# A change to a kernel

A Trainium2 kernel in raw Bass. Each change is traced through the code before it is run; then its result is given, and at the end why.

## The inputs

From the reference program:

~~~python
kernel_name = 'mk_adaln_d1_jaxref_r8_1c12f7'
~~~

The reference program's inputs, by name, type and shape:

~~~text
L0_attn_hidden_states: float32 [4, 512, 256]
L0_attn_Wq: float32 [2048, 256]
L0_attn_bq: float32 [2048]
L0_attn_Wk: float32 [2048, 256]
L0_attn_bk: float32 [2048]
L0_attn_Wv: float32 [2048, 256]
L0_attn_bv: float32 [2048]
L0_attn_Wo: float32 [256, 2048]
L0_attn_bo: float32 [256]
L0_ffn_W_fc: float32 [1024, 256]
L0_ffn_W_proj: float32 [256, 1024]
L0_c: float32 [4, 256]
L0_wmod: float32 [256, 1536]
~~~

## The kernel

This version passes the check below. Parts that the changes do not touch are left out, as marked.

~~~python
from contextlib import ExitStack
import numpy as np
import concourse.bass as bass
from concourse import mybir
F32 = mybir.dt.float32
F16 = mybir.dt.float16
BF16 = mybir.dt.bfloat16
ALU = mybir.AluOpType
ACT = mybir.ActivationFunctionType
AX_X = mybir.AxisListType.X
P = 128
B, S, D, H, HD, F = 4, 512, 256, 16, 128, 1024
INNER = H * HD
DC = D // P
FC = F // P
QT = S // P
J = 4
QUADS = H // J
GROUP = 64
HID = 3
NG = 2 * F * D // P // GROUP
W_SCALE = 16.0
WO_SCALE = 64.0
P_SCALE = 1024.0
CTX_UNSCALE = 1.0 / P_SCALE
OUT_UNSCALE = 1.0 / (W_SCALE * WO_SCALE)
LN_EPS = 1e-5
RMS_EPS = float(np.finfo(np.float32).eps)
MASKED = -1e30
SA, CA, GA, SB, CB, GB = range(6)
S_OFF = {3: 0, 2: 512, 0: 896, 1: 1024}
S_COLS = 1280
S_BANKS = [(3,), (2, 0), (1,)]
T_OFF = {0: 0, 1: 512, 3: 896, 2: 1024}
T_USES = [(0,), (1, 3), (2,)]
T_WIDTH = [512, 512, 256]
def adaln_block(nc, xT, wqkvT, bqkv, woT, bvT, bo, wfc, wproj, cT, wmod, rope, out):
    with ExitStack() as ctx:
        def sb(name, shape, dt):
            return ctx.enter_context(nc.sbuf_tensor(name, shape, dt))
        def sem(name):
            return ctx.enter_context(nc.semaphore(name))
        w_split = sb("w_split", [P, 2, 3, DC, INNER], F16)
# ... lines 44 to 49 left out
        stage_w = arena[:, 0:3072].rearrange("p (m c n) -> p m c n", m=3, c=DC)
# ... lines 51 to 68 left out
        wmod_sb = residual[:, :, :, :].rearrange("p k c n -> p (k c n)").rearrange("p (c n) -> p c n", c=DC)
# ... lines 70 to 88 left out
        c_sb = sb("c_sb", [P, DC * B], F32)
# ... lines 90 to 92 left out
        c_silu = sb("c_silu", [P, DC, B], F32)
        mod = sb("mod", [P, 6, DC, B], F32)
# ... lines 95 to 102 left out
        t_scale = sb("t_scale", [P, NG], BF16)
        t_thr = sb("t_thr", [P, NG], F32)
        def pbank(name, shape=(P, 512), dt=F32):
            return ctx.enter_context(nc.psum_tensor(name, list(shape), dt))
        qk_bank = [pbank("q_bank"), pbank("k_bank")]
        s_bank = pbank("s_bank", (P, 3, 512))
        s_flat = s_bank[:, :, :].rearrange("p a n -> p (a n)")
        t_bank = [pbank("t_bank0"), pbank("t_bank1")]
        ctx_bank = pbank("ctx_bank")
        x_loaded, c_loaded, wmod_loaded, rope_loaded, bias_loaded = map(
            sem, ("x_loaded", "c_loaded", "wmod_loaded", "rope_loaded", "bias_loaded"))
        w_loaded, wo_loaded, tern_loaded, xres_loaded, out_stored = map(
            sem, ("w_loaded", "wo_loaded", "tern_loaded", "xres_loaded", "out_stored"))
        consts, w_hi, w_lo, wo_hi, wo_lo, bias_scaled = map(
            sem, ("consts", "w_hi", "w_lo", "wo_hi", "wo_lo", "bias_scaled"))
        c_exped, silu_step, mod_psum, mod_ready, gate_step, bo_psum, gates_ready = map(
            sem, ("c_exped", "silu_step", "mod_psum", "mod_ready", "gate_step", "bo_psum", "gates_ready"))
        tern_step, tern_parts, tern_signed = map(sem, ("tern_step", "tern_parts", "tern_signed"))
        t_full, t_free = sem("t_full"), sem("t_free")
        q_psum, k_psum, q_swap, k_swap, q_cos, k_cos = map(
            sem, ("q_psum", "k_psum", "q_swap", "k_swap", "q_cos", "k_cos"))
        rope_sin, rope_done, qk_hi, q_lo, k_lo = map(sem, ("rope_sin", "rope_done", "qk_hi", "q_lo", "k_lo"))
# ... lines 125 to 135 left out
        LN_USES = 2
        TURNS = 4
        MS_USES = 2
        QUAD_USES = 3 * J + QT
        FIRST_USES = LN_USES + TURNS + QT
        LOOP_BASE = LN_USES + FIRST_USES + 2 * (QUAD_USES + LN_USES)
        BATCH_USES = QUADS * QUAD_USES + LN_USES + FC + MS_USES
        class Uses:
            def __init__(self, base):
                self.base, self.n = base, 0
            def next(self):
                self.n += 1
                return self.base + (self.n - 1), t_bank[(self.n - 1) % 2]
        class Norm:
            def __init__(self, L, b, x, to, shift, scale, slots=slots_b):
                self.L, self.b, self.x, self.to, self.shift, self.scale = L, b, x, to, shift, scale
                self.d, self.sq, self.sum, self.rs = slots[:, 0:2], slots[:, 2:4], slots[:, 4], slots[:, 5]
        def first_norm(b):
            return Norm(b, b, x_in, h_split[:, :, :, b * S:(b + 1) * S], SA, CA,
                        slots_b if b < 2 else residual[:, :, :, :].rearrange("p k c n -> p (k c) n"))
        def second_norm(b):
            return Norm(b + B, b, x_mid, h2_split, SB, CB)
        def schedule(eng, quad, out_product, norm_step, ffn):
            for q in range(3):
                quad(q, 0, q * J, q * J - J, Uses(LN_USES + (q > 0) * (FIRST_USES + (q - 1) * (QUAD_USES + LN_USES))),
                     norm=first_norm(q + 1), first=q == 0)
            with eng.Fori(0, B - 1) as b:
                u = b * BATCH_USES + LOOP_BASE
                g = b * QUADS + QUADS
                quad(g - 1, b, 3 * J, 2 * J, Uses(u))
                quad(g, b + 1, 0, H - J, Uses(u + QUAD_USES))
                out_product(b)
                quad(g + 1, b + 1, J, 0, Uses(u + 2 * QUAD_USES), norm=second_norm(b))
                ffn(b, Uses(u + (3 * QUAD_USES + LN_USES)))
                quad(g + 2, b + 1, 2 * J, J, Uses(u + (3 * QUAD_USES + LN_USES + FC + MS_USES)))
            b, g = B - 1, B * QUADS
            u = b * BATCH_USES + LOOP_BASE
            quad(g - 1, b, 3 * J, 2 * J, Uses(u))
            quad(g, B, 0, H - J, Uses(u + QUAD_USES), drain=True)
            out_product(b)
            uses = Uses(u + QUAD_USES + 3 * J)
            for step in range(J):
                norm_step(step, second_norm(b), uses)
            ffn(b, uses)
        def column(i):
            return slice(i, i + 1) if isinstance(i, int) else bass.ds(i, 1)
        def runs(first, drain, j):
            return not drain, not (first and j == 0) and not (drain and j > 0), \
                (not first or j >= 2) and not (drain and j >= 2), \
                (not first or j >= 3) and not (drain and j >= 3), not first
        @block.sync
        def _(sp):
            def load_x(b):
                if b > 0:
                    sp.wait_ge(ln_squared, DC * b)
                    sp.wait_ge(ln_summed, b)
                sp.dma_start(x_in[:, :, :], xT[:, :, b * S:(b + 1) * S].rearrange("c p n -> p c n")).then_inc(x_loaded, 16)
            def load_w(q):
                if q > 0:
                    sp.wait_ge(w_hi, 3 * q)
                    sp.wait_ge(w_lo, 3 * q)
                for m in range(3):
                    sp.dma_start(stage_w[:, m], wqkvT[m, :, :, q * 512:(q + 1) * 512].rearrange("c p n -> p c n"))\
                        .then_inc(w_loaded, 16)
            load_x(0)
            sp.dma_start(c_sb[:, :], cT).then_inc(c_loaded, 16)
            sp.dma_start(bias_raw[:, :, :], bqkv).then_inc(bias_loaded, 16)
            sp.dma_start(bias_v[:, :], bvT).then_inc(bias_loaded, 16)
            sp.dma_start(bias_o[:, :], bo).then_inc(bias_loaded, 16)
            sp.dma_start(wmod_sb, wmod.rearrange("c p n -> p c n")).then_inc(wmod_loaded, 16)
            load_w(0)
            sp.dma_start(cos_sin[:, :, :], rope).then_inc(rope_loaded, 16)
            sp.dma_start(stage_t[:, 0:NG // 2].rearrange("p (c g) n -> p c g n", c=FC), wfc.rearrange("(c p) (g n) -> p c g n", p=P, n=GROUP)).then_inc(tern_loaded, 16)
            sp.dma_start(stage_t[:, NG // 2:NG].rearrange("p (c g) n -> p c g n", c=DC), wproj.rearrange("(c p) (g n) -> p c g n", p=P, n=GROUP)).then_inc(tern_loaded, 16)
            load_x(1)
            for q in range(1, QUADS):
                load_w(q)
            sp.wait_ge(w_hi, 3 * QUADS)
            sp.wait_ge(w_lo, 3 * QUADS)
            sp.dma_start(stage_wo, woT.rearrange("h p n -> p h n")).then_inc(wo_loaded, 16)
            load_x(2)
            load_x(3)
            sp.wait_ge(ln_lo, DC * B)
            sp.wait_ge(mod_psum, 1)
            for b in range(B):
                sp.dma_start(x_res, xT[:, :, b * S:(b + 1) * S].rearrange("c p n -> p c n")).then_inc(xres_loaded, 16)
                sp.wait_ge(y_done, DC * b + DC)
                sp.dma_start(out[:, :, b * S:(b + 1) * S].rearrange("c p n -> p c n"), y_out).then_inc(out_stored, 16)
                sp.wait_ge(out_stored, 16 * (b + 1))
        @block.gpsimd
        def _(pool):
            for tile, value in ((ident, 0.0), (ident_b, 0.0), (mask, 0.0), (ones_d, 1.0 / D), (ones_f, 1.0 / F)):
                nc.gpsimd.memset(tile[:, :], value).then_inc(consts, 1)
            pool.wait_ge(consts, 5)
            for tile in (ident, ident_b):
                nc.gpsimd.affine_select(out=tile[:, :], in_=tile[:, :], compare_op=ALU.not_equal, fill=1.0, base=0,
                                        pattern=[[-1, P]], channel_multiplier=1).then_inc(consts, 1)
            nc.gpsimd.affine_select(out=mask[:, :], in_=mask[:, :], compare_op=ALU.is_ge, fill=MASKED, base=0,
                                    pattern=[[-1, P]], channel_multiplier=1).then_inc(consts, 1)
            def norm_step(step, norm, uses):
                if step == 0:
                    if norm.shift == SB:
                        pool.wait_ge(x_mid_done, norm.b * DC + DC)
                    else:
                        pool.wait_ge(x_loaded, 16 * (norm.L + 1))
                        if norm.L > 0:
                            pool.wait_ge(ln_lo, DC * norm.L)
                    nc.gpsimd.tensor_tensor(norm.sum, norm.x[:, 0], norm.x[:, 1], ALU.add).then_inc(ln_summed, 1)
                if step == 1:
                    pool.wait_ge(ln_squared, DC * (norm.L + 1))
                    nc.gpsimd.tensor_tensor(norm.sum, norm.sq[:, 0], norm.sq[:, 1], ALU.add).then_inc(ln_varsum, 1)
            def quad(g, b, h_lead, h_lag, uses, norm=None, first=False, drain=False):
                for j in range(J):
                    n = g * J + j
# ... lines 250 to 263 left out
                    if split:
                        o = (j + 1) % 2
                        pool.wait_ge(qk_hi, n * 2 - 1)
                        nc.gpsimd.tensor_tensor(q_split[:, o, 1], rotated[:, o, 0], q_split[:, o, 0],
                                                ALU.subtract).then_inc(q_lo, 1)
                    if first and j == 1:
                        pool.wait_ge(tern_parts, 3)
                        pool.wait_ge(tern_step, 3)
                        nc.gpsimd.tensor_tensor(tern_sign, tern_sign, t_scale[:, :].unsqueeze(2).to_broadcast([P, NG, GROUP]),
                                                ALU.mult).then_inc(tern_signed, 1)
            def out_product(b):
                pass
            def ffn(b, uses):
                for c in range(1, FC):
# ... lines 278 to 280 left out
                    nc.gpsimd.tensor_tensor(ffn_acc, ffn_acc if c > 1 else ffn_sq[:, 0], ffn_sq[:, c % 2],
                                            ALU.add).then_inc(f_summed, 1)
                pool.wait_ge(f_rrms, b + 1)
                for m, evacuated in enumerate((y_out_act, y_out_dve)):
                    pool.wait_ge(evacuated, b + 1)
                    nc.gpsimd.tensor_tensor(y_out[:, m], y_out[:, m], ffn_rr, ALU.mult).then_inc(y_scaled, 1)
                for m in range(DC):
                    pool.wait_ge(y_scaled, b * DC + (m + 1))
                    nc.gpsimd.tensor_tensor(y_out[:, m], y_out[:, m], x_mid[:, m], ALU.add).then_inc(y_done, 1)
            for step in range(2):
                norm_step(step, first_norm(0), None)
            pool.wait_ge(rope_loaded, 16)
            schedule(pool, quad, out_product, norm_step, ffn)
        @block.scalar
        def _(act):
            def split_w(q):
                act.wait_ge(w_loaded, 48 * (q + 1))
                for m in range(3):
                    nc.scalar.activation(w_split[:, 0, m, :, q * 512:(q + 1) * 512], stage_w[:, m], ACT.Copy,
                                         scale=W_SCALE).then_inc(w_hi, 1)
            def inverse_root(x, log_done, done, count):
                nc.scalar.activation(x, x, ACT.Ln).then_inc(log_done, 1)
                act.wait_ge(log_done, count + 1)
                nc.scalar.activation(x, x, ACT.Exp, scale=-0.5).then_inc(done, 1)
            def norm_step(step, norm, uses):
                if step == 0:
                    u, _ = uses.next()
                    act.wait_ge(t_free, u + 1)
                    for c in range(DC):
                        nc.scalar.activation(norm.sq[:, c], norm.d[:, c], ACT.Square).then_inc(ln_squared, 1)
                if step == 1:
                    u, _ = uses.next()
                    act.wait_ge(t_free, u + 1)
                    inverse_root(norm.rs, ln_log, ln_rstd, norm.L)
                if step == 2:
                    for c in range(DC):
                        act.wait_ge(ln_mod, norm.L * DC + (c + 1))
                        nc.scalar.activation(norm.to[:, 0, c], norm.d[:, c], ACT.Copy).then_inc(ln_hi, 1)
            def swap_halves(n, i, psum_done, done, h, fresh):
                half = HD // 2
                act.wait_ge(psum_done, n + 1)
                if not fresh:
                    act.wait_ge(rope_done, n * 2 + (i - 1))
                nc.scalar.activation(swapped[0:half, i], qk_bank[i][half:HD, :], ACT.Identity,
                                     bias=bias_qk[half:HD, i, column(h)])
                nc.scalar.activation(swapped[half:HD, i], qk_bank[i][0:half, :], ACT.Identity,
                                     bias=bias_qk[0:half, i, column(h)]).then_inc(done, 1)
            def ctx_high(n, h):
                act.wait_ge(ctx_psum, n - 3)
                nc.scalar.activation(ctx_split[:, 0, h], ctx_bank[:, :], ACT.Copy, scale=CTX_UNSCALE).then_inc(ctx_hi, 1)
            def quad(g, b, h_lead, h_lag, uses, norm=None, first=False, drain=False):
                for j in range(J):
                    n = g * J + j
                    project, split, score, _, value = runs(first, drain, j)
                    for use, w in enumerate(T_WIDTH):
                        if value:
                            u, bank = uses.next()
                            act.wait_ge(t_full, u + 1)
                            nc.scalar.activation(pT_split[:, 0, 512 * use:512 * use + w], bank[:, 0:w],
                                                 ACT.Copy).then_inc(pT_hi, 1)
                        if use == 0 and value and j > 0:
                            ctx_high(n - 1, h_lag + j - 1)
# ... lines 343 to 346 left out
                    if split:
# ... lines 348 to 350 left out
                        for i, to in enumerate((q_split, k_split)):
                            act.wait_ge(rope_done, n * 2 + (i - 1))
                            nc.scalar.activation(to[:, o, 0], rotated[:, o, i], ACT.Copy).then_inc(qk_hi, 1)
                    if norm:
                        norm_step(j, norm, uses)
                    if score:
                        for bank, tiles in enumerate(S_BANKS):
                            act.wait_ge(max_done, n * 3 + (bank - 5))
                            for qt in tiles:
                                o, w = S_OFF[qt], P * (qt + 1)
                                nc.scalar.activation(prob[:, j % 2, o:o + w], s_flat[:, o:o + w], ACT.Exp,
                                                     bias=neg_max[:, j % 2, qt:qt + 1],
                                                     accum_out=row_sum[:, j % 2, qt:qt + 1]).then_inc(exp_done, 1)
                    if first and j < QUADS - 1:
                        split_w(j + 1)
                    if first and j == 0:
                        act.wait_ge(tern_loaded, 32)
                        nc.scalar.activation(tern_wb, stage_t, ACT.Copy).then_inc(tern_parts, 1)
                        act.wait_ge(mod_psum, 1)
                        act.wait_ge(tern_parts, 1)
                        nc.scalar.activation(tern_abs, tern_wb, ACT.Abs).then_inc(tern_parts, 1)
                        nc.scalar.activation(tern_sign, tern_wb, ACT.Sign).then_inc(tern_parts, 1)
                    if first and j == B - 1:
                        act.wait_ge(tern_step, 6)
                        act.wait_ge(wo_loaded, 16)
                        nc.scalar.activation(wo_split[:, 0], stage_wo, ACT.Copy, scale=WO_SCALE).then_inc(wo_hi, 1)
                        for _ in range(TURNS):
                            uses.next()
                for tt in range(QT):
                    if project:
                        u, bank = uses.next()
                        act.wait_ge(t_full, u + 1)
                        nc.scalar.activation(v_split[:, 0, tt], bank[:, :], ACT.Copy).then_inc(v_hi, 1)
                    if value and tt == 0:
                        ctx_high(n, h_lag + J - 1)
            def out_product(b):
                act.wait_ge(gates_ready, 1)
                act.wait_ge(xres_loaded, b * 16 + 16)
                for m in range(DC):
                    nc.scalar.activation(x_res[:, m], x_res[:, m], ACT.Identity,
                                         bias=gate_bo[:, m, column(b)]).then_inc(res_biased, 1)
            def ffn(b, uses):
                for c in range(FC):
# ... lines 394 to 399 left out
                    if c >= HID:
                        act.wait_ge(y_chunk, b * FC + (c - HID + 1))
                    nc.scalar.activation(hid_split[:, c % HID, 0], ffn_h[:, c % 2], ACT.Copy).then_inc(f_hi, 1)
                    if c >= 2:
                        act.wait_ge(f_summed, b * (FC - 1) + max(c - 2, 1))
                    nc.scalar.activation(ffn_sq[:, c % 2], ffn_h[:, c % 2], ACT.Square).then_inc(f_squared, 1)
                act.wait_ge(y_chunk, b * FC + FC)
                nc.scalar.activation(y_out[:, 0], qk_bank[0][:, :], ACT.Copy,
                                     scale=gate[:, 1, 0, column(b)]).then_inc(y_out_act, 1)
                for _ in range(MS_USES):
                    u, _ = uses.next()
                act.wait_ge(t_free, u + 1)
                inverse_root(ffn_rr, f_log, f_rrms, b)
            nc.scalar.preload_act_table_set("natural_log_exp_and_others")
            act.wait_ge(c_loaded, 16)
            nc.scalar.activation(c_exp[:, :], c_sb[:, :], ACT.Exp, scale=-1.0).then_inc(c_exped, 1)
            split_w(0)
            uses = Uses(0)
            for step in range(J):
                norm_step(step, first_norm(0), uses)
            act.wait_ge(bias_scaled, 1)
            schedule(act, quad, out_product, norm_step, ffn)
        @block.vector
        def _(dve):
            def split_w(q):
                dve.wait_ge(w_loaded, 48 * (q + 1))
                for m in range(3):
                    dve.wait_ge(w_hi, 3 * q + m + 1)
                    nc.vector.scalar_tensor_tensor(out=w_split[:, 1, m, :, q * 512:(q + 1) * 512], in0=stage_w[:, m],
                                                   scalar=W_SCALE, in1=w_split[:, 0, m, :, q * 512:(q + 1) * 512],
                                                   op0=ALU.mult, op1=ALU.subtract).then_inc(w_lo, 1)
            def norm_step(step, norm, uses):
                x, L = norm.x, norm.L
                if step == 0:
                    u, bank = uses.next()
                    dve.wait_ge(t_full, u + 1)
                    nc.vector.tensor_tensor(norm.d[:, 0], x[:, 0], bank[:, :], ALU.subtract)
                    nc.vector.tensor_tensor(norm.d[:, 1], x[:, 1], bank[:, :], ALU.subtract).then_inc(t_free, 1)
                if step == 1:
                    u, bank = uses.next()
                    dve.wait_ge(t_full, u + 1)
                    nc.vector.tensor_scalar(norm.rs, bank[:, :], LN_EPS, None, ALU.add).then_inc(t_free, 1)
                if step == 2:
                    dve.wait_ge(ln_rstd, L + 1)
                    for c in range(DC):
                        nc.vector.tensor_tensor(norm.d[:, c], norm.d[:, c], norm.rs, ALU.mult).then_inc(ln_norm, 1)
                    for c in range(DC):
                        dve.wait_ge(ln_norm, L * DC + (c + 1))
                        nc.vector.tensor_scalar(norm.d[:, c], norm.d[:, c], mod[:, norm.scale, c, column(norm.b)],
                                                mod[:, norm.shift, c, column(norm.b)], ALU.mult, ALU.add).then_inc(ln_mod, 1)
                if step == 3:
                    for c in range(DC):
                        dve.wait_ge(ln_hi, L * DC + (c + 1))
                        nc.vector.tensor_tensor(norm.to[:, 1, c], norm.d[:, c], norm.to[:, 0, c],
                                                ALU.subtract).then_inc(ln_lo, 1)
            def times_cos(n, i, swap_done, done, h, fresh):
                dve.wait_ge(swap_done, n + 1)
                if not fresh:
                    dve.wait_ge(rope_done, n * 2 + (i - 1))
                nc.vector.scalar_tensor_tensor(out=turned[:, i], in0=qk_bank[i][:, :], scalar=bias_qk[:, i, column(h)],
                                               in1=cos_sin[:, 0], op0=ALU.add, op1=ALU.mult).then_inc(done, 1)
            def scale_probs(n, slot):
                dve.wait_ge(exp_done, n * 4 - 8)
                nc.vector.reciprocal(row_rcp[:, slot], row_sum[:, slot]).then_inc(rcp_done, 1)
                dve.wait_ge(rcp_done, n - 2)
                for qt in (3, 2, 0, 1):
                    o, w = S_OFF[qt], P * (qt + 1)
                    last = nc.vector.tensor_scalar(prob[:, slot, o:o + w], prob[:, slot, o:o + w],
                                                   row_rcp[:, slot, qt:qt + 1], P_SCALE, ALU.mult, ALU.mult)
                last.then_inc(prob_done, 1)
            def ctx_low(n, h):
                dve.wait_ge(ctx_hi, n - 3)
                nc.vector.scalar_tensor_tensor(out=ctx_split[:, 1, h], in0=ctx_bank[:, :], scalar=CTX_UNSCALE,
                                               in1=ctx_split[:, 0, h], op0=ALU.mult, op1=ALU.subtract).then_inc(ctx_free, 1)
            def quad(g, b, h_lead, h_lag, uses, norm=None, first=False, drain=False):
                for j in range(J):
                    n = g * J + j
                    project, split, score, normalise, value = runs(first, drain, j)
                    for use, w in enumerate(T_WIDTH):
                        if value:
# ... lines 480 to 482 left out
                            nc.vector.tensor_tensor(pT_split[:, 1, cols], bank[:, 0:w], pT_split[:, 0, cols],
                                                    ALU.subtract).then_inc(t_free, 1)
                        if use == 0 and normalise:
                            scale_probs(n, 1 - j % 2)
# ... lines 487 to 492 left out
                    for bank, tiles in enumerate(S_BANKS):
                        if score:
                            dve.wait_ge(s_psum, n * 3 + (bank - 5))
                            for qt in tiles:
                                o, w = S_OFF[qt], P * (qt + 1)
                                last = nc.vector.tensor_reduce(neg_max[:, j % 2, qt:qt + 1], s_flat[:, o:o + w], AX_X,
                                                               ALU.max, negate=True)
                            last.then_inc(max_done, 1)
                    if split:
                        o = (j + 1) % 2
                        dve.wait_ge(qk_hi, n * 2)
                        nc.vector.tensor_tensor(k_split[:, o, 1], rotated[:, o, 1], k_split[:, o, 0],
                                                ALU.subtract).then_inc(k_lo, 1)
                    if project:
                        times_cos(n, 1, k_swap, k_cos, h_lead + j, first and j == 0)
                    if first and j < QUADS - 1:
                        split_w(j + 1)
                    if first and j == 1:
                        ternary_masks()
                    if first and j == 2:
                        ternary_products()
                    if first and j == B - 1:
                        dve.wait_ge(wo_hi, 1)
                        nc.vector.scalar_tensor_tensor(out=wo_split[:, 1], in0=stage_wo, scalar=WO_SCALE, in1=wo_split[:, 0],
                                                       op0=ALU.mult, op1=ALU.subtract).then_inc(wo_lo, 1)
                        make_gates()
                        move_ternary(uses)
                for tt in range(QT):
                    if project:
                        _, bank = uses.next()
                        dve.wait_ge(v_hi, g * QT + (tt + 1))
                        nc.vector.tensor_tensor(v_split[:, 1, tt], bank[:, :], v_split[:, 0, tt],
                                                ALU.subtract).then_inc(t_free, 1)
                    if value and tt == 0:
                        ctx_low(n, h_lag + J - 1)
            def make_gates():
                flat = [mod[:, k].rearrange("p c b -> p (c b)") for k in (GA, GB)]
                for i in range(2):
                    nc.vector.tensor_scalar(gate_sign[:, i], flat[i], 0.0, 2.0, ALU.is_ge, ALU.mult).then_inc(gate_step, 1)
                    nc.vector.tensor_scalar(gate_mag[:, i], flat[i], -1.0, None, ALU.mult).then_inc(gate_step, 1)
                dve.wait_ge(gate_step, 4)
                for i in range(2):
                    nc.vector.tensor_tensor(gate_mag[:, i], gate_mag[:, i], flat[i], ALU.max).then_inc(gate_step, 1)
                dve.wait_ge(gate_step, 6)
                for i in range(2):
                    nc.vector.tensor_scalar(gate_mag[:, i], gate_mag[:, i], 0.25, None, ALU.max).then_inc(gate_step, 1)
                dve.wait_ge(bo_psum, 1)
                nc.vector.tensor_tensor(bo_eff[:, :], ctx_bank[:, 96:96 + DC], bias_o[:, :], ALU.add).then_inc(ctx_free, 1)
                dve.wait_ge(ctx_free, 1)
                dve.wait_ge(gate_step, 8)
                for i in range(2):
                    nc.vector.scalar_tensor_tensor(out=gate[:, i].rearrange("p c b -> p (c b)"), in0=gate_sign[:, i],
                                                   scalar=-1.0, in1=gate_mag[:, i], op0=ALU.add, op1=ALU.mult)\
                        .then_inc(gate_step, 1)
                dve.wait_ge(gate_step, 10)
                for m in range(DC):
                    nc.vector.tensor_scalar(gate_bo[:, m], gate[:, 0, m], bo_eff[:, m:m + 1], None, ALU.mult)\
                        .then_inc(gate_step, 1)
                dve.wait_ge(gate_step, 12)
                nc.vector.tensor_scalar(gate[:, 0], gate[:, 0], OUT_UNSCALE, None, ALU.mult).then_inc(gates_ready, 1)
            def wide(x):
                return x[:, :].unsqueeze(2).to_broadcast([P, NG, GROUP])
            def ternary_masks():
                dve.wait_ge(tern_parts, 2)
                nc.vector.tensor_reduce(t_sum[:, :], tern_abs, AX_X, ALU.add).then_inc(tern_step, 1)
                dve.wait_ge(tern_step, 1)
                nc.vector.tensor_scalar(t_mean[:, :], t_sum[:, :], 1.0 / GROUP, None, ALU.mult).then_inc(tern_step, 1)
                dve.wait_ge(tern_step, 2)
                nc.vector.tensor_scalar(t_scale[:, :], t_mean[:, :], 1e-8, None, ALU.max).then_inc(tern_step, 1)
                dve.wait_ge(tern_step, 3)
                nc.vector.tensor_scalar(t_thr[:, :], t_scale[:, :], 0.5 + 2.0 ** -9, None, ALU.mult).then_inc(tern_step, 1)
                dve.wait_ge(tern_step, 4)
                dve.wait_ge(tern_parts, 3)
                nc.vector.tensor_tensor(tern_mask, tern_abs, wide(t_thr), ALU.is_gt).then_inc(tern_step, 1)
            def ternary_products():
                dve.wait_ge(tern_step, 5)
                dve.wait_ge(tern_signed, 1)
                nc.vector.tensor_tensor(tern_q, tern_mask, tern_sign, ALU.mult).then_inc(tern_step, 1)
            def move_ternary(uses):
                for turn in range(TURNS):
                    u, bank = uses.next()
                    dve.wait_ge(t_full, u + 1)
                    dst = w1T[:, turn] if turn < DC else w2T[:, (turn - DC) * FC // 2:(turn - DC + 1) * FC // 2]\
                        .rearrange("p c n -> p (c n)")
                    nc.vector.tensor_copy(dst, bank[:, :].bitcast(BF16)).then_inc(t_free, 1)
            def out_product(b):
                for m in range(DC):
                    dve.wait_ge(wo_psum, b * DC + (m + 1))
                    dve.wait_ge(res_biased, b * DC + (m + 1))
                    nc.vector.scalar_tensor_tensor(out=x_mid[:, m], in0=qk_bank[m][:, :], scalar=gate[:, 0, m, column(b)],
                                                   in1=x_res[:, m], op0=ALU.mult, op1=ALU.add).then_inc(x_mid_done, 1)
            def ffn(b, uses):
                for c in range(FC + 1):
                    if c < FC:
                        u, bank = uses.next()
                        dve.wait_ge(t_full, u + 1)
                        if c >= 2:
                            dve.wait_ge(f_relu2, b * FC + (c - 1))
                        nc.vector.tensor_scalar(ffn_relu[:, c % 2], bank[:, :], 0.0, None, ALU.max).then_inc(t_free, 1)
                    if c > 0:
                        dve.wait_ge(f_hi, b * FC + c)
                        nc.vector.tensor_tensor(hid_split[:, (c - 1) % HID, 1], ffn_h[:, (c - 1) % 2],
                                                hid_split[:, (c - 1) % HID, 0], ALU.subtract).then_inc(f_lo, 1)
                dve.wait_ge(y_chunk, b * FC + FC)
                nc.vector.tensor_scalar(y_out[:, 1], qk_bank[1][:, :], gate[:, 1, 1, column(b)], None,
                                        ALU.mult).then_inc(y_out_dve, 1)
                half = S // MS_USES
                for part in range(MS_USES):
                    u, bank = uses.next()
                    dve.wait_ge(t_full, u + 1)
                    nc.vector.tensor_scalar(ffn_rr[:, part * half:(part + 1) * half], bank[:, 0:half], RMS_EPS, None,
                                            ALU.add).then_inc(t_free, 1)
            dve.wait_ge(c_exped, 1)
            nc.vector.tensor_scalar(c_den[:, :], c_exp[:, :], 1.0, None, ALU.add).then_inc(silu_step, 1)
            dve.wait_ge(silu_step, 1)
            nc.vector.reciprocal(c_rcp[:, :], c_den[:, :]).then_inc(silu_step, 1)
            dve.wait_ge(silu_step, 2)
            nc.vector.tensor_tensor(c_silu[:, :, :].rearrange("p c b -> p (c b)"), c_sb[:, :], c_rcp[:, :],
                                    ALU.mult).then_inc(silu_step, 1)
            dve.wait_ge(bias_loaded, 48)
            nc.vector.tensor_scalar(bias_qk[:, :, :], bias_raw[:, :, :], W_SCALE, None, ALU.mult).then_inc(bias_scaled, 1)
            dve.wait_ge(mod_psum, 1)
            for k in range(6):
                nc.vector.tensor_scalar(mod[:, k].rearrange("p c b -> p (c b)"), ctx_bank[:, k * DC * B:(k + 1) * DC * B],
                                        1.0 if k in (CA, CB) else 0.0, None, ALU.add).then_inc(mod_ready, 1)
            dve.wait_ge(mod_ready, 6)
            split_w(0)
            uses = Uses(0)
            for step in range(J):
                norm_step(step, first_norm(0), uses)
            dve.wait_ge(rope_loaded, 16)
            dve.wait_ge(bias_scaled, 1)
            schedule(dve, quad, out_product, norm_step, ffn)
        @block.tensor
        def _(pe):
            def product(dst, parts, start=True, stop=True):
                for i, (lhsT, rhs) in enumerate(parts):
                    last = nc.tensor.matmul(dst, lhsT, rhs, start=start and i == 0, stop=stop and i == len(parts) - 1)
                return last
            def three(a, b):
                return [(a(0), b(0)), (a(0), b(1)), (a(1), b(0))]
            def norm_step(step, norm, uses):
                if step < 2:
                    u, bank = uses.next()
                    if not (isinstance(u, int) and u < 2):
                        pe.wait_ge(t_free, u - 1)
                    pe.wait_ge((ln_summed, ln_varsum)[step], norm.L + 1)
                    nc.tensor.matmul(bank[:, :], ones_d[:, :], norm.sum, start=True, stop=True).then_inc(t_full, 1)
            def project_head(n, i, b, h, done, free, fresh):
                if not fresh:
                    pe.wait_ge(free, n)
                parts = [p for c in range(DC) for p in three(
                    lambda t, c=c: w_split[:, t, i, c, bass.ds(h * HD, HD)],
                    lambda t, c=c: h_split[:, t, c, bass.ds(b * S, S)])]
                product(qk_bank[i][:, :], parts).then_inc(done, 1)
            def scores(n, j, fresh):
                pe.wait_ge(q_lo, n - 1)
                pe.wait_ge(k_lo, n - 1)
                for bank, tiles in enumerate(S_BANKS):
                    if not fresh:
                        pe.wait_ge(exp_done, n * 4 - 12 + (1, 3, 4)[bank])
                    for qt in tiles:
                        o, w = S_OFF[qt], P * (qt + 1)
                        product(s_flat[:, o:o + w], three(lambda t: q_split[:, j % 2, t, qt * P:(qt + 1) * P],
                                                          lambda t: k_split[:, j % 2, t, 0:w]), stop=False)
                        last = nc.tensor.matmul(s_flat[:, o + w - P:o + w], ident_b[:, :], mask[:, :], start=False, stop=True)
                    last.then_inc(s_psum, 1)
# ... lines 660 to 670 left out
            def apply_values(n, j, uses, fresh):
                pe.wait_ge(t_free, uses.base + uses.n)
                if not fresh:
                    pe.wait_ge(ctx_free, n - 3)
                for kt in range(QT):
                    w = (QT - kt) * P
                    parts = three(lambda t: v_split[:, t, kt, j * HD:(j + 1) * HD],
                                  lambda t: pT_split[:, t, T_OFF[kt]:T_OFF[kt] + w])
                    last = product(ctx_bank[:, kt * P:S], parts, start=kt == 0, stop=kt == QT - 1)
                last.then_inc(ctx_psum, 1)
            def project_values(b, h, uses, fresh):
                for tt in range(QT):
                    u, bank = uses.next()
                    pe.wait_ge(t_free, u - 1)
                    parts = [p for c in range(DC) for p in three(
                        lambda t, c=c: h_split[:, t, c, bass.ds(b * S + tt * P, P)],
                        lambda t, c=c: w_split[:, t, 2, c, bass.ds(h * HD, J * HD)])]
                    product(bank[:, :], parts).then_inc(t_full, 1)
            def quad(g, b, h_lead, h_lag, uses, norm=None, first=False, drain=False):
                if not drain:
                    pe.wait_ge(ln_lo, (b + 1) * DC)
                if isinstance(g, int) and g < QUADS:
                    pe.wait_ge(w_lo, 3 * (g + 1))
                if norm and norm.shift == SB:
                    pe.wait_ge(x_mid_done, norm.b * DC + DC)
# ... lines 696 to 705 left out
                        project_head(n, 1, b, h_lead + j, k_psum, k_cos, first and j == 0)
                    if value:
                        turn_probs(n, j, 2, uses)
                    if norm:
                        norm_step(j, norm, uses)
                    if score:
                        scores(n, j, first and j == 2)
                    if value:
                        apply_values(n, j, uses, False)
                if first:
                    effective_bias()
                    turn_ternary(uses)
                if project:
                    project_values(b, h_lead, uses, first)
            def effective_bias():
                pe.wait_ge(wo_loaded, 16)
                pe.wait_ge(bias_loaded, 48)
                pe.wait_ge(mod_ready, 6)
                for m in range(DC):
                    last = product(ctx_bank[:, 96 + m:97 + m],
                                   [(stage_wo[:, h, m * P:(m + 1) * P], bias_v[:, h:h + 1]) for h in range(H)])
                last.then_inc(bo_psum, 1)
            def turn_ternary(uses):
                pe.wait_ge(tern_step, 6)
                w1 = tern_q[:, 0:NG // 2].rearrange("p g n -> p (g n)").rearrange("p (c d) -> p c d", c=FC)
                w2 = tern_q[:, NG // 2:NG].rearrange("p g n -> p (g n)").rearrange("p (m f) -> p m f", m=DC)
                for turn in range(TURNS):
                    u, bank = uses.next()
                    pe.wait_ge(t_free, u - 1)
                    to = bank[:, :].bitcast(BF16)
                    for k in range(8):
                        if turn < DC:
                            block_in = w1[:, k, turn * P:(turn + 1) * P]
                        else:
                            c, m = (turn - DC) * FC // 2 + k // DC, k % DC
                            block_in = w2[:, m, c * P:(c + 1) * P]
                        last = nc.tensor.transpose(to[:, k * P:(k + 1) * P], block_in, ident_b[:, :])
                    last.then_inc(t_full, 1)
            def out_product(b):
                heads = b * H + H
                pe.wait_ge(w_lo, 3 * QUADS)
                pe.wait_ge(wo_lo, 1)
                pe.wait_ge(ctx_free, heads + 1)
# ... lines 749 to 753 left out
                    def part(h, **ends):
                        return product(qk_bank[m][:, :], three(lambda t: wo_split[:, t, h, m * P:(m + 1) * P],
                                                               lambda t: ctx_split[:, t, h]), **ends)
# ... lines 757 to 760 left out
            def ffn(b, uses):
# ... lines 762 to 766 left out
                for c in range(FC + 2):
# ... lines 768 to 772 left out
                    if c >= 2:
                        pe.wait_ge(f_lo, b * FC + (c - 1))
                        for m in range(DC):
                            last = product(qk_bank[m][:, :], [(w2T[:, c - 2, m * P:(m + 1) * P], hid_split[:, (c - 2) % HID, t])
                                                              for t in range(2)], start=c == 2, stop=c == FC + 1)
                        last.then_inc(y_chunk, 1)
                pe.wait_ge(f_summed, b * (FC - 1) + (FC - 1))
                half = S // MS_USES
                for part in range(MS_USES):
                    u, bank = uses.next()
                    pe.wait_ge(t_free, u - 1)
                    nc.tensor.matmul(bank[:, 0:half], ones_f[:, :], ffn_acc[:, part * half:(part + 1) * half],
                                     start=True, stop=True).then_inc(t_full, 1)
                pe.wait_ge(y_out_act, b + 1)
                pe.wait_ge(y_out_dve, b + 1)
            pe.wait_ge(silu_step, 3)
            pe.wait_ge(wmod_loaded, 16)
            for k in range(6 * DC):
                last = product(ctx_bank[:, k * B:(k + 1) * B],
                               [(wmod_sb[:, c, k * P:(k + 1) * P], c_silu[:, c]) for c in range(DC)])
            last.then_inc(mod_psum, 1)
            pe.wait_ge(consts, 8)
            uses = Uses(0)
            for step in range(2):
                norm_step(step, first_norm(0), uses)
            schedule(pe, quad, out_product, norm_step, ffn)
def _rope_tables():
    d = np.arange(0, HD, 2, dtype=np.float32) / np.float32(HD)
    inv_freq = np.float32(1.0) / np.power(np.float32(10000.0), d)
    angle = (np.arange(S, dtype=np.float32)[:, None] * inv_freq[None, :]).astype(np.float64).T
    scale = float(HD) ** -0.25 / W_SCALE
    cos, sin = np.cos(angle) * scale, np.sin(angle) * scale
    table = np.stack([np.concatenate([cos, cos]), np.concatenate([-sin, sin])], 1)
    return np.ascontiguousarray(table.astype(np.float32))
def kernel(**inputs):
# ... lines 808 to 825 left out
    args = [nc.dram_tensor(k, v.shape, mybir.dt.from_np(v.dtype), kind="ExternalInput").ap() for k, v in arrays.items()]
    out = nc.dram_tensor("out_T", (DC, P, B * S), F32, kind="ExternalOutput").ap()
# ... lines 828 to 831 left out
~~~

## The check

Each version is built for the chip and then run in the instruction-level simulator with its race detector on. The run must end, and the outputs must be finite and agree with the reference within bounds. A version can fail by a data race, a semaphore race, a deadlock, NaN or inf, wrong values, a read of memory that it has not written, or a refusal by the build. The simulator fills memory that was never written with NaN and refuses most reads of bytes that still belong to an earlier tile. The race detector takes semaphore waits and drains, with what follows from them, as order. Queue order serves between TensorE's matmuls and transposes, except in the row-tile case below; on another engine it does not order a compute instruction's write after an earlier compute instruction's read, whatever the distance. It also counts as data races, when nothing orders them, two engines on one PSUM bank and 32-partition quadrant, reads included; two matmuls from different row tiles of one tiling mode into one bank and quadrant; and two Pool instructions in which different Q7 cores both read or both write the same 16 partitions, the cores being counted from each operand's start partition. A wait on an engine's compute instruction covers its earlier compute instructions. Most reads of SBUF or PSUM bytes last written under another tensor's name are refused, padding included.

## Change 1, to the kernel above

~~~diff
--- before.py
+++ after.py
@@ -197,14 +197,18 @@
                 for m in range(3):
                     sp.dma_start(stage_w[:, m], wqkvT[m, :, :, q * 512:(q + 1) * 512].rearrange("c p n -> p c n"))\
                         .then_inc(w_loaded, 16)
+            def load_wmod(first, kinds):
+                cols = slice(first * D, (first + kinds) * D)
+                sp.dma_start(wmod_sb[:, :, cols], wmod[:, :, cols].rearrange("c p n -> p c n")).then_inc(wmod_loaded, 16)
+            sp.dma_start(c_sb[:, :], cT).then_inc(c_loaded, 16)
             load_x(0)
-            sp.dma_start(c_sb[:, :], cT).then_inc(c_loaded, 16)
+            load_wmod(SA, 2)
+            load_w(0)
             sp.dma_start(bias_raw[:, :, :], bqkv).then_inc(bias_loaded, 16)
             sp.dma_start(bias_v[:, :], bvT).then_inc(bias_loaded, 16)
             sp.dma_start(bias_o[:, :], bo).then_inc(bias_loaded, 16)
-            sp.dma_start(wmod_sb, wmod.rearrange("c p n -> p c n")).then_inc(wmod_loaded, 16)
-            load_w(0)
             sp.dma_start(cos_sin[:, :, :], rope).then_inc(rope_loaded, 16)
+            load_wmod(GA, 4)
             sp.dma_start(stage_t[:, 0:NG // 2].rearrange("p (c g) n -> p c g n", c=FC), wfc.rearrange("(c p) (g n) -> p c g n", p=P, n=GROUP)).then_inc(tern_loaded, 16)
             sp.dma_start(stage_t[:, NG // 2:NG].rearrange("p (c g) n -> p c g n", c=DC), wproj.rearrange("(c p) (g n) -> p c g n", p=P, n=GROUP)).then_inc(tern_loaded, 16)
             load_x(1)
@@ -216,7 +220,7 @@
             load_x(2)
             load_x(3)
             sp.wait_ge(ln_lo, DC * B)
-            sp.wait_ge(mod_psum, 1)
+            sp.wait_ge(mod_psum, 2)
             for b in range(B):
                 sp.dma_start(x_res, xT[:, :, b * S:(b + 1) * S].rearrange("c p n -> p c n")).then_inc(xres_loaded, 16)
                 sp.wait_ge(y_done, DC * b + DC)
@@ -293,11 +297,10 @@
             schedule(pool, quad, out_product, norm_step, ffn)
         @block.scalar
         def _(act):
-            def split_w(q):
-                act.wait_ge(w_loaded, 48 * (q + 1))
-                for m in range(3):
-                    nc.scalar.activation(w_split[:, 0, m, :, q * 512:(q + 1) * 512], stage_w[:, m], ACT.Copy,
-                                         scale=W_SCALE).then_inc(w_hi, 1)
+            def split_w(q, m):
+                act.wait_ge(w_loaded, 48 * q + 16 * (m + 1))
+                nc.scalar.activation(w_split[:, 0, m, :, q * 512:(q + 1) * 512], stage_w[:, m], ACT.Copy,
+                                     scale=W_SCALE).then_inc(w_hi, 1)
             def inverse_root(x, log_done, done, count):
                 nc.scalar.activation(x, x, ACT.Ln).then_inc(log_done, 1)
                 act.wait_ge(log_done, count + 1)
@@ -362,11 +365,12 @@
                                                      bias=neg_max[:, j % 2, qt:qt + 1],
                                                      accum_out=row_sum[:, j % 2, qt:qt + 1]).then_inc(exp_done, 1)
                     if first and j < QUADS - 1:
-                        split_w(j + 1)
+                        for m in range(3):
+                            split_w(j + 1, m)
                     if first and j == 0:
                         act.wait_ge(tern_loaded, 32)
                         nc.scalar.activation(tern_wb, stage_t, ACT.Copy).then_inc(tern_parts, 1)
-                        act.wait_ge(mod_psum, 1)
+                        act.wait_ge(mod_psum, 2)
                         act.wait_ge(tern_parts, 1)
                         nc.scalar.activation(tern_abs, tern_wb, ACT.Abs).then_inc(tern_parts, 1)
                         nc.scalar.activation(tern_sign, tern_wb, ACT.Sign).then_inc(tern_parts, 1)
@@ -413,21 +417,19 @@
             nc.scalar.preload_act_table_set("natural_log_exp_and_others")
             act.wait_ge(c_loaded, 16)
             nc.scalar.activation(c_exp[:, :], c_sb[:, :], ACT.Exp, scale=-1.0).then_inc(c_exped, 1)
-            split_w(0)
             uses = Uses(0)
-            for step in range(J):
+            for step in range(3):
                 norm_step(step, first_norm(0), uses)
+                split_w(0, step)
             act.wait_ge(bias_scaled, 1)
             schedule(act, quad, out_product, norm_step, ffn)
         @block.vector
         def _(dve):
-            def split_w(q):
-                dve.wait_ge(w_loaded, 48 * (q + 1))
-                for m in range(3):
-                    dve.wait_ge(w_hi, 3 * q + m + 1)
-                    nc.vector.scalar_tensor_tensor(out=w_split[:, 1, m, :, q * 512:(q + 1) * 512], in0=stage_w[:, m],
-                                                   scalar=W_SCALE, in1=w_split[:, 0, m, :, q * 512:(q + 1) * 512],
-                                                   op0=ALU.mult, op1=ALU.subtract).then_inc(w_lo, 1)
+            def split_w(q, m):
+                dve.wait_ge(w_hi, 3 * q + m + 1)
+                nc.vector.scalar_tensor_tensor(out=w_split[:, 1, m, :, q * 512:(q + 1) * 512], in0=stage_w[:, m],
+                                               scalar=W_SCALE, in1=w_split[:, 0, m, :, q * 512:(q + 1) * 512],
+                                               op0=ALU.mult, op1=ALU.subtract).then_inc(w_lo, 1)
             def norm_step(step, norm, uses):
                 x, L = norm.x, norm.L
                 if step == 0:
@@ -441,6 +443,7 @@
                     nc.vector.tensor_scalar(norm.rs, bank[:, :], LN_EPS, None, ALU.add).then_inc(t_free, 1)
                 if step == 2:
                     dve.wait_ge(ln_rstd, L + 1)
+                    dve.wait_ge(mod_ready, 2 if norm.shift == SA else 6)
                     for c in range(DC):
                         nc.vector.tensor_tensor(norm.d[:, c], norm.d[:, c], norm.rs, ALU.mult).then_inc(ln_norm, 1)
                     for c in range(DC):
@@ -506,7 +509,10 @@
                     if project:
                         times_cos(n, 1, k_swap, k_cos, h_lead + j, first and j == 0)
                     if first and j < QUADS - 1:
-                        split_w(j + 1)
+                        for m in range(3):
+                            split_w(j + 1, m)
+                    if first and j == 0:
+                        take_mod(GA, 4, 2)
                     if first and j == 1:
                         ternary_masks()
                     if first and j == 2:
@@ -526,6 +532,7 @@
                     if value and tt == 0:
                         ctx_low(n, h_lag + J - 1)
             def make_gates():
+                dve.wait_ge(mod_ready, 6)
                 flat = [mod[:, k].rearrange("p c b -> p (c b)") for k in (GA, GB)]
                 for i in range(2):
                     nc.vector.tensor_scalar(gate_sign[:, i], flat[i], 0.0, 2.0, ALU.is_ge, ALU.mult).then_inc(gate_step, 1)
@@ -602,6 +609,11 @@
                     dve.wait_ge(t_full, u + 1)
                     nc.vector.tensor_scalar(ffn_rr[:, part * half:(part + 1) * half], bank[:, 0:half], RMS_EPS, None,
                                             ALU.add).then_inc(t_free, 1)
+            def take_mod(first, kinds, part):
+                dve.wait_ge(mod_psum, part)
+                for k in range(first, first + kinds):
+                    nc.vector.tensor_scalar(mod[:, k].rearrange("p c b -> p (c b)"), ctx_bank[:, k * DC * B:(k + 1) * DC * B],
+                                            1.0 if k in (CA, CB) else 0.0, None, ALU.add).then_inc(mod_ready, 1)
             dve.wait_ge(c_exped, 1)
             nc.vector.tensor_scalar(c_den[:, :], c_exp[:, :], 1.0, None, ALU.add).then_inc(silu_step, 1)
             dve.wait_ge(silu_step, 1)
@@ -609,17 +621,17 @@
             dve.wait_ge(silu_step, 2)
             nc.vector.tensor_tensor(c_silu[:, :, :].rearrange("p c b -> p (c b)"), c_sb[:, :], c_rcp[:, :],
                                     ALU.mult).then_inc(silu_step, 1)
+            uses = Uses(0)
+            norm_step(0, first_norm(0), uses)
+            take_mod(SA, 2, 1)
+            norm_step(1, first_norm(0), uses)
+            split_w(0, 0)
             dve.wait_ge(bias_loaded, 48)
             nc.vector.tensor_scalar(bias_qk[:, :, :], bias_raw[:, :, :], W_SCALE, None, ALU.mult).then_inc(bias_scaled, 1)
-            dve.wait_ge(mod_psum, 1)
-            for k in range(6):
-                nc.vector.tensor_scalar(mod[:, k].rearrange("p c b -> p (c b)"), ctx_bank[:, k * DC * B:(k + 1) * DC * B],
-                                        1.0 if k in (CA, CB) else 0.0, None, ALU.add).then_inc(mod_ready, 1)
-            dve.wait_ge(mod_ready, 6)
-            split_w(0)
-            uses = Uses(0)
-            for step in range(J):
-                norm_step(step, first_norm(0), uses)
+            norm_step(2, first_norm(0), uses)
+            split_w(0, 1)
+            norm_step(3, first_norm(0), uses)
+            split_w(0, 2)
             dve.wait_ge(rope_loaded, 16)
             dve.wait_ge(bias_scaled, 1)
             schedule(dve, quad, out_product, norm_step, ffn)
@@ -712,11 +724,20 @@
                         scores(n, j, first and j == 2)
                     if value:
                         apply_values(n, j, uses, False)
+                    if first and j == 0:
+                        pe.wait_ge(mod_ready, 2)
+                        modulations(GA, 4, 2)
                 if first:
                     effective_bias()
                     turn_ternary(uses)
                 if project:
                     project_values(b, h_lead, uses, first)
+            def modulations(first, kinds, part):
+                pe.wait_ge(wmod_loaded, 16 * part)
+                for k in range(first * DC, (first + kinds) * DC):
+                    last = product(ctx_bank[:, k * B:(k + 1) * B],
+                                   [(wmod_sb[:, c, k * P:(k + 1) * P], c_silu[:, c]) for c in range(DC)])
+                last.then_inc(mod_psum, 1)
             def effective_bias():
                 pe.wait_ge(wo_loaded, 16)
                 pe.wait_ge(bias_loaded, 48)
@@ -785,16 +806,12 @@
                                      start=True, stop=True).then_inc(t_full, 1)
                 pe.wait_ge(y_out_act, b + 1)
                 pe.wait_ge(y_out_dve, b + 1)
+            pe.wait_ge(consts, 8)
             pe.wait_ge(silu_step, 3)
-            pe.wait_ge(wmod_loaded, 16)
-            for k in range(6 * DC):
-                last = product(ctx_bank[:, k * B:(k + 1) * B],
-                               [(wmod_sb[:, c, k * P:(k + 1) * P], c_silu[:, c]) for c in range(DC)])
-            last.then_inc(mod_psum, 1)
-            pe.wait_ge(consts, 8)
             uses = Uses(0)
-            for step in range(2):
-                norm_step(step, first_norm(0), uses)
+            norm_step(0, first_norm(0), uses)
+            modulations(SA, 2, 1)
+            norm_step(1, first_norm(0), uses)
             schedule(pe, quad, out_product, norm_step, ffn)
 def _rope_tables():
     d = np.arange(0, HD, 2, dtype=np.float32) / np.float32(HD)
~~~

### Trace

1. Hunks in diff order.
 - SP: c load moves first; `load_wmod(SA, 2)`, `load_w(0)`, the biases and rope are issued, then `load_wmod(GA, 4)`; both wmod pieces increment `wmod_loaded`.
 - SP's later wait becomes `mod_psum` 2.
 - ACT `split_w(q, m)` waits `48 * q + 16 * (m + 1)` on `w_loaded`, in place of `48 * (q + 1)`.
 - ACT quad: loops over m; the wait before `tern_abs` becomes `mod_psum` 2.
 - ACT prologue: three norm steps interleaved with `split_w(0, step)`.
 - DVE `split_w(q, m)` drops its `w_loaded` wait.
 - DVE norm step 2 gains a `mod_ready` wait; quad gains `take_mod(GA, 4, 2)` at first, j=0; `make_gates` gains `mod_ready` 6.
 - DVE prologue: reordered, with `take_mod(SA, 2, 1)`.
 - PE: `modulations(SA, 2, 1)` between norm steps 0 and 1, and `modulations(GA, 4, 2)` after quad 0, j=0, behind `mod_ready` 2; bank is `ctx_bank`.

2. wmod columns. SA and CA are kinds 0 and 1, so columns 0:512 load first. GA is 2, and `load_wmod(GA, 4)` takes 512:1536. `modulations(SA, 2, 1)` runs k from 0 to 3, reading columns 0:512 and writing `ctx_bank` 0:16. `modulations(GA, 4, 2)` runs k from 4 to 11, reading 512:1536 and writing 16:48. All 12 products of the old loop remain. Shapes agree: a [P, 2, cols] destination against a source rearranged to the same shape.

3. `ctx_bank` reuse. Does PE write part 2 while DVE reads part 1? DVE makes two `mod_ready` increments after its reads of 0:8 and 8:16; PE has `pe.wait_ge(mod_ready, 2)`. Part 2's reader waits `mod_psum` 2, and `effective_bias` waits `mod_ready` 6 before writing columns 96:98. Each product is a two-matmul group finished before the next begins, so clearing the bank's bits with the start flag harms no open sum. `apply_values` is not run in first, since `value` is `not first`. The bank is safe.

4. Mod values. DVE norm step 2 reads `mod` kinds SA and CA after `mod_ready` 2. Second norms read SB and CB after 6, and gates after 6. The DVE read-after-write has its waits.

5. Deadlock in the prologue. PE norm 0 needs `ln_summed` 1 from Pool, which needs only `x_loaded`. DVE norm 0 then gives `t_free` 1; ACT squares to `ln_squared` 2; Pool gives `ln_varsum` 1. PE part 1 needs `wmod_loaded` 16 and then does norm 1. DVE takes part 1, then norm 1 gives `t_free` 2. DVE `split_w(0, 0)` needs `w_hi` 1, which ACT gives after its step 0. ACT inverts the root after `t_free` 2 and gives `w_hi` 2; its step 2 needs `ln_mod`, from DVE step 2, which needs only `ln_rstd` 1 and `mod_ready` 2. DVE `split_w(0, 1)` has `w_hi` 2. ACT gives `ln_hi` 2 and then `w_hi` 3; DVE step 3 and `split_w(0, 2)` follow. No cycle.

6. Deadlock in quad 0, j=0. ACT waits `mod_psum` 2 only after `split_w(1, m)`. PE reaches part 2 after `norm_step(0, first_norm(1))`, which needs `ln_summed` 2: Pool needs `x_loaded` 32 and `ln_lo` 2. SP's `load_x(1)` needs `ln_squared` 2 and `ln_summed` 1. PE then needs `wmod_loaded` 32, which is issued early without a wait. DVE's `split_w(1, m)` needs ACT's `w_hi` 4 to 6, which precede ACT's wait. It closes.

7. The wmod storage. `wmod_sb` covers `residual`, 3072 floats. Norms 2 and 3 put scratch there, first in quad 1. DVE's step 0 waits `t_full` from a PE matmul issued after part 2, and PE completes in order, so part 2's reads are finished. SP's `x_res` load waits `mod_psum` 2. Where `tern_wb` lies is left out, so nothing is claimed about it; `tern_abs` and `tern_sign` have the moved wait.

8. DVE `split_w` without its load wait. It reads `stage_w[:, m]` after `w_hi` reaches 3q+m+1, given by an ACT instruction that itself followed ACT's `w_loaded` wait. The chain carries the load's order only if ACT's wait truly means load m has landed.

9. ACT's wait by numbers, q=0. SP runs `for m in range(3)` with three `dma_start(...).then_inc(w_loaded, 16)` and nothing between them. ACT's m=0 waits 16, m=1 waits 32, m=2 waits 48. Can 16 be met otherwise than by load 0's full 16? The Trainium skill's page on DMA says each of the engines posts its own +1 as its share lands, that completion is not FIFO per issuing engine, and that two DMAs in flight sharing one semaphore can satisfy a wait before the earlier one landed. With 128 partitions each load uses 16 engines; 10 increments from load 0 and 6 from load 1 make 16 while part of `stage_w[:, 0]` is missing. The old wait, 48, needed all three. In the quad loop for q=1, waits of 64, 80 and 96 have the same hole, while 96 is exact because `load_w(2)` is held behind `w_hi` 6 and `w_lo` 6.

10. Does some other wait close it? For q=0, ACT's step 0 waits `t_free` 1, which follows `x_loaded` 16 and `c_loaded` 16, both on other semaphores and earlier DMAs. Nothing covers `w_loaded` of a single piece. The hole stays open.

11. `wmod_loaded` likewise. `load_wmod(GA, 4)` is issued with no wait after `load_wmod(SA, 2)`, and PE waits 16 for the first. Increments of the second can fill the count, so the 16 wait is ambiguous; the 32 wait is exact. By contrast `x_loaded` 16*(L+1) is sound: each later load waits for work that consumed the earlier one.

12. Weighing. The buffers, bank, values and wait cycles hold. Two semaphores have intermediate waits that increments of different in-flight DMAs can meet: `wmod_loaded` at 16 and `w_loaded` at 16 and 32. That is present on every schedule, as the loads are issued back to back. The unordered `stage_w` reads are its consequence, so a semaphore race is the forecast, with a data race the second candidate.

Verdict before the run: it fails with a semaphore race (chance of passing: 8 in 100).

### Result

The version failed with a semaphore race.

~~~text
SemaphoreRace: PE (I-4425) waits for semaphore $102 wmod_loaded >= 16, which can be met by SP (I-54) (incremented it to 16) and also by SP (I-62) (incremented it to 32): on hardware the wait may pass after either.
~~~

## Trying a fix

Step 11 found this fault: SP I-54 is `load_wmod(SA, 2)`, I-62 is `load_wmod(GA, 4)`, and PE I-4425 is the wait for 16 on `wmod_loaded` in `modulations(SA, 2, 1)`. Step 9 names the same slip on `w_loaded`. Separate semaphores for pieces in flight together mend both without delaying a load.

~~~diff
--- before.py
+++ after.py
@@ -120,4 +120,6 @@
         tern_step, tern_parts, tern_signed = map(sem, ("tern_step", "tern_parts", "tern_signed"))
         t_full, t_free = sem("t_full"), sem("t_free")
+        wmod_part = [wmod_loaded, sem("wmod_rest_loaded")]
+        w_part = [w_loaded, sem("wk_loaded"), sem("wv_loaded")]
         q_psum, k_psum, q_swap, k_swap, q_cos, k_cos = map(
             sem, ("q_psum", "k_psum", "q_swap", "k_swap", "q_cos", "k_cos"))
@@ -197,11 +199,11 @@
                 for m in range(3):
                     sp.dma_start(stage_w[:, m], wqkvT[m, :, :, q * 512:(q + 1) * 512].rearrange("c p n -> p c n"))\
-                        .then_inc(w_loaded, 16)
-            def load_wmod(first, kinds):
+                        .then_inc(w_part[m], 16)
+            def load_wmod(first, kinds, part):
                 cols = slice(first * D, (first + kinds) * D)
-                sp.dma_start(wmod_sb[:, :, cols], wmod[:, :, cols].rearrange("c p n -> p c n")).then_inc(wmod_loaded, 16)
+                sp.dma_start(wmod_sb[:, :, cols], wmod[:, :, cols].rearrange("c p n -> p c n")).then_inc(wmod_part[part - 1], 16)
             sp.dma_start(c_sb[:, :], cT).then_inc(c_loaded, 16)
             load_x(0)
-            load_wmod(SA, 2)
+            load_wmod(SA, 2, 1)
             load_w(0)
             sp.dma_start(bias_raw[:, :, :], bqkv).then_inc(bias_loaded, 16)
@@ -209,5 +211,5 @@
             sp.dma_start(bias_o[:, :], bo).then_inc(bias_loaded, 16)
             sp.dma_start(cos_sin[:, :, :], rope).then_inc(rope_loaded, 16)
-            load_wmod(GA, 4)
+            load_wmod(GA, 4, 2)
             sp.dma_start(stage_t[:, 0:NG // 2].rearrange("p (c g) n -> p c g n", c=FC), wfc.rearrange("(c p) (g n) -> p c g n", p=P, n=GROUP)).then_inc(tern_loaded, 16)
             sp.dma_start(stage_t[:, NG // 2:NG].rearrange("p (c g) n -> p c g n", c=DC), wproj.rearrange("(c p) (g n) -> p c g n", p=P, n=GROUP)).then_inc(tern_loaded, 16)
@@ -299,5 +301,5 @@
         def _(act):
             def split_w(q, m):
-                act.wait_ge(w_loaded, 48 * q + 16 * (m + 1))
+                act.wait_ge(w_part[m], 16 * (q + 1))
                 nc.scalar.activation(w_split[:, 0, m, :, q * 512:(q + 1) * 512], stage_w[:, m], ACT.Copy,
                                      scale=W_SCALE).then_inc(w_hi, 1)
@@ -734,5 +736,5 @@
                     project_values(b, h_lead, uses, first)
             def modulations(first, kinds, part):
-                pe.wait_ge(wmod_loaded, 16 * part)
+                pe.wait_ge(wmod_part[part - 1], 16)
                 for k in range(first * DC, (first + kinds) * DC):
                     last = product(ctx_bank[:, k * B:(k + 1) * B],
~~~

Each wmod semaphore now receives one load's 16. Each weight semaphore receives 16 per q, and the next q's load follows `w_hi` and `w_lo` at 3q, hence ACT's wait for the previous one. Every wait therefore names its own load. Three more semaphores should fit. The remaining risk is storage in left-out lines: an early user of bytes under `wmod_sb` might overlap part 2, which now runs later than the old product. A pass is likely. Chance of passing: 85 in 100.

The patched version passed the check.

The pass confirms that the split semaphores satisfy the check; the patched version was not run on a chip. No run tested the `w_part` hunks alone, so the run does not prove that half needed. The patch cures the fault and adds no wait: the DMAs stay in flight together and the split into pieces is kept. It costs three more semaphores. The forecast's risk of an overlap under `wmod_sb`, a guess at left-out lines, did not show.

## Why change 1 failed

The deciding rule is in the Trainium skill's DMA page: a DMA's 16 comes as single increments from engines that finish independently, so a count below the full total of the DMAs in flight together on one semaphore names none of them.

Before the change one wmod DMA made 16 exact, and ACT's `split_w` waited for `48 * (q + 1)`, a whole batch.

A chip could be harmed: the skill page reports stale data from this sharing on trn2. Here PE could multiply wmod columns that have not landed. This kernel was not run on a chip.

The trace in hindsight. The forecast was right. Step 11 found the reported wait. Steps 9 and 10 found the same fault in `w_loaded` at 16 and 32 and, for q=1, at 64 and 80; the first two waits of q=2 and q=3 have it too. The message does not report `w_loaded`, but the patched version removes that sharing as well.

Steps 9 to 11 decide the case, and they hold but for one slip: step 9 lists 96 among the q=1 waits that have the hole, while its own next clause rightly calls 96 exact. Step 7 is incomplete: for norm 2, Pool's write of `norm.sum` reaches `residual` before the DVE write it tests. Pool's `pool.wait_ge(ln_lo, DC * norm.L)`, 4 there, orders it, because DVE reaches that count after `take_mod(GA, 4, 2)`. Step 7 leaves the place of `tern_wb` open on left-out lines. The pass of the patched version, with the same order of work, supports the closings in steps 3 to 7.

To carry over. When one DMA or one batch wait is split so that consumers wait for pieces, check each intermediate count: if a later DMA on the same semaphore can be issued before that wait is met, the count does not name the piece.
